# A change to a kernel

A Trainium2 kernel in raw Bass. Each change is traced through the code before it is run; then its result is given, and at the end why.

## The inputs

From the reference program:

~~~python
kernel_name = 'mk_prb_d1_jaxref_r4_5be171'
~~~

The reference program's inputs, by name, type and shape:

~~~text
L0_attn_x: float32 [8, 512, 256]
L0_attn_WQ: float32 [256, 256]
L0_attn_WK: float32 [256, 256]
L0_attn_WV: float32 [256, 256]
L0_attn_WO: float32 [256, 256]
L0_ffn_Wq: float32 [16, 256, 64]
L0_ffn_Wk: float32 [16, 256, 64]
L0_ffn_Wv: float32 [16, 8, 256, 64]
L0_ffn_Wo: float32 [16, 8, 64, 256]
L0_ffn_Wsel_v: float32 [16, 8, 256]
L0_ffn_Wsel_o: float32 [16, 8, 256]
L0_ffn_ln1_g: float32 [256]
L0_ffn_ln1_b: float32 [256]
L0_ffn_ln2_g: float32 [256]
L0_ffn_ln2_b: float32 [256]
L0_ffn_W1: float32 [256, 1024]
L0_ffn_b1: float32 [1024]
L0_ffn_W2: float32 [1024, 256]
L0_ffn_b2: float32 [256]
~~~

## The kernel

This version passes the check below. Parts that the changes do not touch are left out, as marked.

~~~python
from contextlib import ExitStack
import concourse.bass as bass
from concourse import mybir
B, S, D = 8, 512, 256
H = 16
CA = D // H
P, E = 64, 8
F = 1024
NROT = 32
HALF = NROT // 2
EPS = 1e-5
NP = 128
TT = S // NP
KC = D // NP
FC = F // NP
# ... lines 16 to 22 stand in the diff
SIG_ONE = 17.4
PAIRS = B * HP
SLOTS = 8
# ... lines 26 to 64 stand in the diff
        return kind in (INNER, LAST, TAIL)
    if job[0] in AHEAD:
        return kind in (PRO, FIRST, INNER)
    return kind in (FIRST, INNER, LAST)
# ... lines 69 to 75 stand in the diff
W_BASE[LAST] = W_BASE[INNER]
W_BASE[TAIL] = W_BASE[LAST] + len(W_JOBS[LAST])
def w_at(kind, it, job):
    i = W_BASE[kind] + W_JOBS[kind].index(job)
    return i % 2, it * (NW // 2) + i // 2, it * NW + i
# ... lines 81 to 86 left out
        if kind in (FIRST, INNER, LAST):
# ... lines 88 to 92 left out
for i in range(2):
    T_BASE[PRO, i] = 0
    T_BASE[FIRST, i] = len(T_JOBS[PRO, i])
    T_BASE[INNER, i] = T_BASE[LAST, i] = T_BASE[FIRST, i] + len(T_JOBS[FIRST, i]) - NT[i]
# ... lines 97 to 110 stand in the diff
        def sb(name, shape, dt=f32):
            return ctx.enter_context(nc.sbuf_tensor(name, shape, dt))
        def sem(name):
            return ctx.enter_context(nc.semaphore(name))
        ident_sb = sb("ident_sb", [NP, NP])
# ... lines 116 to 118 left out
        rank_sb = sb("rank_sb", [NP, E])
        b1_sb = sb("b1_sb", [NP, FC])
        zero_hb = sb("zero_hb", [NP, S], bf16)
        primer = sb("primer", [1, 8])
# ... lines 123 to 125 left out
        wq_l = sb("wq_l", [NP, KC, NPROJ], f32r)
        wv_h = sb("wv_h", [NP, 2, KC, S], f32r)
        wv_l = sb("wv_l", [NP, 2, KC, S], f32r)
        wo_h = sb("wo_h", [NP, E, D], f32r)
        wo_l = sb("wo_l", [NP, E, D], f32r)
# ... lines 131 to 136 stand in the diff
        part = sb("part", [NP, 4, TT, 3, CA], bf16)
        stack = sb("stack", [NP, 4, TT, 6, CA], bf16)
        stackT = sb("stackT", [STK, 4, S], bf16)
        q_h = sb("q_h", [NP, S], f32r)
        q_l = sb("q_l", [NP, S], f32r)
        k_h = sb("k_h", [NP, S], f32r)
        k_l = sb("k_l", [NP, S], f32r)
        vm = sb("vm", [NP, 2, S])
        v_next = sb("v_next", [NP, TT, 2, P])
        v_sb = sb("v_sb", [NP, TT, 2, P])
        va_next = sb("va_next", [NP, TT, 2, CA])
# ... lines 148 to 157 left out
        u_h = sb("u_h", [NP, 2, S], f32r)
        u_l = sb("u_l", [NP, 2, S], f32r)
        a_out = sb("a_out", [4 * STRIP, S])
        stats = sb("stats", [NP, TT, 6])
        mv = sb("mv", [NP, TT, 2])
# ... lines 163 to 169 stand in the diff
        def rows_view(ap):
# ... lines 171 to 183 stand in the diff
        x_c = x_sb
        s1 = [rows_view(probs[:, 0]), rows_view(pc8[:, 4:6])]
        s1T = probs[:, 1]
        acc = rows_view(pc8[:, 6:8])
# ... lines 188 to 194 left out
        bank = [ctx.enter_context(nc.psum_tensor(f"bank{i}", [NP, S], f32)) for i in range(8)]
# ... lines 196 to 199 left out
        consts_in = sem("consts_in")
# ... lines 201 to 206 left out
        wv_split = [sem("wv_split0"), sem("wv_split1")]
        wo_split = [sem("wo_split0"), sem("wo_split1")]
        norm_step = sem("norm_step")
# ... lines 210 to 226 stand in the diff
        t_full = [sem("t_full0"), sem("t_full1")]
        t_free = [sem("t_free0"), sem("t_free1")]
        s_full = sem("s_full")
# ... lines 230 to 235 left out
        v_ready = sem("v_ready")
# ... lines 237 to 252 left out
        c_full = {n: sem("c_full_" + n) for n in ("w0", "w1", "y0", "y1", "f0", "f1", "z0", "z1")}
        c_free = {n: sem("c_free_" + n) for n in ("w0", "w1", "y0", "y1", "f0", "f1", "z0", "z1")}
# ... lines 255 to 264 left out
        def wo_at(b):
            return 2 * b + 2 if b < B - 1 else 2 * b + 1
        block = ctx.enter_context(nc.Block())
# ... lines 268 to 274 stand in the diff
            def load_wv(p, j):
                sp.dma_start(st[:, j], wv[bass.ds(p, 1), :, j].rearrange("o q c -> (o q) c")).then_inc(st_in[j], 16)
            def load_wo(p, j):
                sp.dma_start(st[:, j], wo[bass.ds(p, 1), :, j].rearrange("o q c -> (o q) c")).then_inc(st_in[j], 16)
            def load_x_rows(b):
                sp.dma_start(x_sb[b % 2], x_v[b]).then_inc(xa_in[b % 2], 16)
            for b in range(2):
                load_x_rows(b)
# ... lines 283 to 318 stand in the diff
                for g in range(2):
# ... lines 320 to 328 stand in the diff
                    sp.wait_ge(wq_split, p + 1)
                    load_wq(p + 1)
                    for j in range(2):
                        sp.wait_ge(wo_split[j], p + 1)
                        load_wv(p + 1, j)
# ... lines 334 to 340 stand in the diff
                        load_wo(p + 1, j)
# ... lines 342 to 363 stand in the diff
            def ends(p):
                body(p, B - 2, INNER, before=(p, B - 3), after=(p + 1, 0), weights=True)
                body(p, B - 1, INNER, before=(p, B - 2), after=(p + 1, 1), more=True)
            body(0, 0, FIRST, after=(0, 2))
# ... lines 368 to 377 left out
            sp.wait_ge(stack_ready, PAIRS)
            sp.wait_ge(qk_high, 2 * PAIRS)
            sp.dma_start(rows_sb, rows).then_inc(c_in, 16)
            sp.wait_ge(v_ready, 8 * PAIRS)
            sp.dma_start(w_out_sb, w_out).then_inc(c_in, 16)
# ... lines 383 to 415 left out
        def _(pool):
# ... lines 417 to 419 left out
            nc.gpsimd.memset(va[:, :, :, CA:CA + 1], 1.0).then_inc(zeroed, 1)
            pool.wait_ge(zeroed, 3)
            def halves(high, low, src, zeros, step, done):
                nc.gpsimd.tensor_tensor(high, src, zeros, ALU.add).then_inc(wsplit_step, 1)
                pool.wait_ge(wsplit_step, step)
                nc.gpsimd.tensor_tensor(low, src, high.bitcast(f32), ALU.subtract).then_inc(done, 1)
# ... lines 426 to 429 left out
            def split_wv(p, j):
                pool.wait_ge(st_in[j], 32 * p + 16)
                halves(wv_h[:, j], wv_l[:, j], st[:, j].rearrange("q (k n) -> q k n", k=KC),
                       zero_hb[:, None, :].to_broadcast([NP, KC, S]), 5 * p + 2 + j, wv_split[j])
            def split_wo(p, j):
                pool.wait_ge(st_in[j], 32 * p + 32)
                es = slice(j * E // 2, (j + 1) * E // 2)
                halves(wo_h[:, es].rearrange("q (a e) d -> q a (e d)", a=2), wo_l[:, es].rearrange("q (a e) d -> q a (e d)", a=2),
# ... lines 438 to 446 stand in the diff
                split_x(b)
                if b in early:
                    early[b]()
            def body(kind, it, p=None, wv_next=False, wo_now=False):
                n = it + 1 if kind != PRO else 0
                def step(k):
                    pool.wait_ge(pool_step, n * 5 + k)
                def proj_done():
                    for t in (TT - 2, TT - 1):
                        at, prior, _ = w_at(kind, it, ("P", t))
                        pool.wait_ge(w_free[at], prior + 1)
# ... lines 458 to 465 left out
                def do(job):
# ... lines 467 to 481 left out
                    elif name == "RD":
# ... lines 483 to 485 left out
                        nc.gpsimd.tensor_tensor(rden_w[:].rearrange("q t j c -> q (t j) c"), rden[:].rearrange("q t j -> q (t j)").unsqueeze(2).to_broadcast([NP, TT * 2, P]),
                                                zero_hb[:].rearrange("q (t c) -> q t c", c=P), ALU.add).then_inc(rden_wide, 1)
                    elif name == "RP":
# ... lines 489 to 494 left out
                        nc.gpsimd.tensor_tensor(rot[:, 3], c, cos, ALU.mult).then_inc(pool_step, 1)
                    elif name == "RS":
                        step(1)
                        nc.gpsimd.tensor_tensor(a, rot[:, 0], rot[:, 1], ALU.subtract)
                        nc.gpsimd.tensor_tensor(c, rot[:, 2], rot[:, 3], ALU.add).then_inc(rope_ready, 1)
                    elif name == "PA":
                        nc.gpsimd.tensor_tensor(part[:, :, :, 0, :], src, zeros, ALU.add).then_inc(pool_step, 1)
                        step(2)
                        nc.gpsimd.tensor_tensor(rest, src, part[:, :, :, 0, :], ALU.subtract).then_inc(pool_step, 1)
                    elif name == "PB":
                        step(3)
                        nc.gpsimd.tensor_tensor(part[:, :, :, 1, :], rest, zeros, ALU.add).then_inc(pool_step, 1)
# ... lines 507 to 513 stand in the diff
                                                zero_hb[:, 0:6 * TT * CA].rearrange("q (g s c) -> q g s c", s=3, c=CA), ALU.add)
                        nc.gpsimd.tensor_copy(sq[:, :, 3:5, :], pq[:, :, 1:2, :].to_broadcast([NP, 2 * TT, 2, CA]))
                        nc.gpsimd.tensor_copy(sq[:, :, 5, :], pq[:, :, 2, :])
                    elif name == "SK":
# ... lines 518 to 520 left out
                for s in range(SLOTS):
# ... lines 522 to 525 left out
                    if wo_now and s == SLOTS - 2:
                        pool.wait_ge(o_done, (it - 1) * E + E // 2)
                        split_wo(p, 0)
                if wo_now:
                    pool.wait_ge(o_done, it * E)
# ... lines 531 to 553 left out
            for b in range(B):
                pool.wait_ge(acc_ready, b + 1)
                nc.gpsimd.tensor_tensor(acc, acc, rows_sb[:, 2:3, :].to_broadcast([NP, TT, D]), ALU.mult).then_inc(fin_step, 1)
                pool.wait_ge(fin_step, 2 * b + 1)
                nc.gpsimd.tensor_tensor(acc, acc, rows_sb[:, 3:4, :].to_broadcast([NP, TT, D]), ALU.add).then_inc(fin_step, 1)
# ... lines 559 to 561 left out
                    pool.wait_ge(out_stored, 16 * b)
                else:
                    pool.wait_ge(rden_out, 16)
# ... lines 565 to 605 stand in the diff
                    for lhs, rhs in ((lh, rh), (lh, rl), (ll, rh)):
                        n += 1
                        last = nc.tensor.matmul(out, lhs, rhs, start=n == 1, stop=n == 3 * len(chunks))
                return last
            def scores(s, n, first=False):
# ... lines 611 to 614 left out
                if s % 2 == 0:
                    for i, (q, k) in enumerate(((q_h, k_h), (q_h, k_l), (q_l, k_h))):
                        for j in range(2):
                            rows_j = slice(j * P, (j + 1) * P)
                            mm = nc.tensor.matmul(sbank[j][:], q[rows_j, qs], k[rows_j, :], start=i == 0, stop=i == 2)
                            if i == 2:
                                mm.then_inc(s_full, 1)
# ... lines 622 to 625 left out
            def body(kind, it):
                n = it + 1 if kind != PRO else 0
                of = it if kind == TAIL else it - 1
                def w_bank(job):
                    at, prior, _ = w_at(kind, it, job)
# ... lines 631 to 637 left out
                def turn(s):
                    for j in range(2):
                        o = t_bank(j, ("turn", s))
                        pe.wait_ge(exp_done, it * UNITS + 2 * s + j + 1)
                        for c in range(TT if s % 2 == 0 else s // 2 + 1):
                            mm = nc.tensor.transpose(o[:, c * NP:(c + 1) * NP], probs[:, s % 2, j, c * NP:(c + 1) * NP], ident_sb[:])
# ... lines 644 to 781 left out
            def turn_y(b):
                for i in range(2):
                    o = c_bank(f"y{i}", b)
                    for t in (2 * i, 2 * i + 1):
                        for k in range(KC):
                            mm = nc.tensor.transpose(o[:, (t % 2) * D + k * NP:(t % 2) * D + (k + 1) * NP], y_sb[:, b, k, t * NP:(t + 1) * NP], ident_sb[:])
                    mm.then_inc(c_full[f"y{i}"], 1)
            def turn_s1(b):
                pe.wait_ge(s1_ready, b + 1)
                for k in range(KC):
                    o = c_bank(f"w{k}", s1T_at(b))
                    for t in range(TT):
                        mm = nc.tensor.transpose(o[:, t * NP:(t + 1) * NP], s1[b % 2][:, t, k * NP:(k + 1) * NP], ident_sb[:])
                    mm.then_inc(c_full[f"w{k}"], 1)
            def hidden(b, f):
# ... lines 797 to 800 left out
                for k in range(KC):
                    mm = nc.tensor.matmul(o[:], w1_sb[:, k, f * NP:(f + 1) * NP], s1T[:, k, :], start=k == 0, stop=k == KC - 1)
                mm.then_inc(c_full[f"f{f % 2}"], 1)
            def rows_of(name, at, lhs, w, chunks):
                for i in range(2):
                    o = c_bank(f"{name}{i}", at)
                    for t in (2 * i, 2 * i + 1):
                        for k in range(chunks):
                            mm = nc.tensor.matmul(o[:, (t % 2) * D:(t % 2 + 1) * D], lhs[:, k, t * NP:(t + 1) * NP], w[:, k, :], start=k == 0, stop=k == chunks - 1)
                    mm.then_inc(c_full[f"{name}{i}"], 1)
# ... lines 811 to 813 left out
            for b in range(B):
# ... lines 815 to 822 left out
                rows_of("z", b, hT, w2_sb, FC)
                pe.wait_ge(aT_ready, b + 1)
# ... lines 825 to 867 stand in the diff
                    act.wait_ge(nmax_ready, n * UNITS + 2 * s + j + 1)
                    kw = {"accum_out": den[:, qt, j:j + 1]} if s % 2 == 0 else {}
                    nc.scalar.activation(probs[:, s % 2, j, 0:w], sbank[j][:, 0:w], ACT.Exp, bias=nmax[:, 2 * s + j:2 * s + j + 1], **kw).then_inc(exp_done, 1)
            def body(kind, it):
                n = it + 1 if kind != PRO else 0
                of = it if kind == TAIL else it - 1
                def turned(s):
                    qt = s // 2
                    m = TT if s % 2 == 0 else qt + 1
                    dst = pt_e if s % 2 == 0 else pt_c
                    for j in range(2):
                        act.wait_ge(t_full[j], t_at(kind, it, j, ("turn", s)) + 1)
                        nc.scalar.activation(dst[:, j, 0:m, qt * NP:(qt + 1) * NP], tbank[j][:, 0:m * NP].rearrange("q (c m) -> q c m", m=NP),
                                             ACT.Copy).then_inc(t_free[j], 1)
                def w_filled(job):
                    at, prior, total = w_at(kind, it, job)
                    act.wait_ge(w_full, total + 1)
                    return wbank[at], w_free[at]
                def do(job):
                    name, i = job
                    if name == "P":
# ... lines 889 to 895 stand in the diff
                    elif name == "SO":
                        act.wait_ge(t_full[i], t_at(kind, it, i, ("ST", i)) + 1)
                        nc.scalar.activation(stackT[:, 2 * i:2 * i + 2, :], tbank[i].bitcast(bf16)[0:STK, :].rearrange("q (g s) -> q g s", g=2),
                                             ACT.Copy, scale=(CA ** -0.5, 1.0)[i]).then_inc(t_free[i], 1)
                    elif name == "AT":
                        o, free = w_filled(job)
                        nc.scalar.activation(oo[:, 0], o[:], ACT.Copy).then_inc(free, 1)
                    elif name == "AC":
                        o, free = w_filled(job)
                        act.wait_ge(a_stored, 32 * of + 16)
                        nc.scalar.activation(a_out[:], o[:], ACT.Copy).then_inc(free, 1)
                    else:
                        act.wait_ge(u_ready, of * E + i + 1)
                        act.wait_ge(o_done, of * E + i - 1) if kind == TAIL or i > 1 else None
                        nc.scalar.activation(u_h[:, i % 2], uf[:, i % 2], ACT.Copy).then_inc(uh_done, 1)
# ... lines 911 to 930 left out
            def s1_out(b):
                for k in range(KC):
                    act.wait_ge(c_full[f"w{k}"], s1T_at(b) + 1)
                    nc.scalar.activation(s1T[:, k, :], cbank[f"w{k}"][:], ACT.Copy).then_inc(c_free[f"w{k}"], 1)
            roots(B)
            s1_out(0)
            for b in range(B):
                for f in range(FC):
# ... lines 939 to 943 left out
                    nc.scalar.activation(hT[:, f, :], cbank[f"f{f % 2}"][:], ACT.Relu, bias=b1_sb[:, f:f + 1]).then_inc(c_free[f"f{f % 2}"], 1)
                if b + 1 < B:
                    s1_out(b + 1)
# ... lines 947 to 953 stand in the diff
            def made(ins):
                nonlocal nb
                nb += 1
                ins.then_inc(norm_step, 1)
                dve.wait_ge(norm_step, nb)
            def normalize(dst, src, n):
                for t in range(TT):
                    last = nc.vector.bn_stats(stats[:, t, :], src(t))
                made(last)
                for t in range(TT):
                    last = nc.vector.bn_aggr(mv[:, t, :], stats[:, t, :])
                made(last)
                nc.vector.tensor_scalar(var[:], mv[:, :, 1], EPS, None, ALU.add).then_inc(var_ready, 1)
# ... lines 967 to 970 left out
                made(nc.vector.tensor_scalar(root[:], root[:], -0.5, 1.5, ALU.mult, ALU.add))
                made(nc.vector.tensor_tensor(rstd[:], rstd[:], root[:], ALU.mult))
                for t in range(TT):
                    last = nc.vector.tensor_scalar(dst[:, t, :], src(t), mv[:, t, 0:1], rstd[:, t:t + 1], ALU.subtract, ALU.mult)
                return last
# ... lines 976 to 1015 stand in the diff
                    dve.wait_ge(s_full, n * UNITS + 2 * s + j + 1)
                    nc.vector.tensor_reduce(nmax[:, 2 * s + j:2 * s + j + 1], sbank[j][:, 0:w], AX.X, ALU.max, negate=True).then_inc(nmax_ready, 1)
            def body(kind, it):
                n = it + 1 if kind != PRO else 0
                of = it if kind == TAIL else it - 1
                def w_filled(job):
                    at, prior, total = w_at(kind, it, job)
                    dve.wait_ge(w_full, total + 1)
                    return wbank[at], w_free[at], prior + 1
                def v_gate(i):
# ... lines 1026 to 1032 stand in the diff
                    m = vm[:, i % 2].rearrange("q (c e) -> q c e", e=E)
# ... lines 1034 to 1043 stand in the diff
                        if i == 0:
                            last = nc.vector.scalar_tensor_tensor(q_l[:], o[:], P ** -0.5, q_h.bitcast(f32)[:], ALU.mult, ALU.subtract)
                        else:
                            last = nc.vector.tensor_tensor(k_l[:], o[:], k_h.bitcast(f32)[:], ALU.subtract)
                        last.then_inc(free, 1)
                    elif name == "RECIP":
# ... lines 1050 to 1052 left out
                        nc.vector.reciprocal(rden[:].rearrange("q t j -> q (t j)"), den[:].rearrange("q t j -> q (t j)")).then_inc(rden_ready, 1)
                    elif name == "ON":
                        _, free, count = w_filled(("AT", 0))
                        dve.wait_ge(free, count)
                        r = t_at(kind, it, 0, ("R", 0)) + 1
                        dve.wait_ge(t_full[0], r)
                        nc.vector.tensor_tensor(oo[:, 1], oo[:, 0], tbank[0][:], ALU.mult).then_inc(t_free[0], 1)
# ... lines 1060 to 1066 left out
                    else:
                        dve.wait_ge(o_done, of * E + E)
                        b = (it + 7) & 7 if kind == INNER else of % B
                        for k in range(KC):
                            y = y_sb[:, bass.ds(b, 1), k, :].rearrange("q o s -> q (o s)")
                            last = nc.vector.tensor_tensor(y, ybank[k][:], y, ALU.add)
# ... lines 1073 to 1115 left out
            for b in range(B):
# ... lines 1117 to 1130 left out
                for i in range(2):
                    dve.wait_ge(c_full[f"w{i}"], wo_at(b) + 1)
                    last = nc.vector.tensor_tensor(x_c[b % 2][:, 2 * i:2 * i + 2, :], cbank[f"w{i}"][:].rearrange("q (t d) -> q t d", t=2), x_c[b % 2][:, 2 * i:2 * i + 2, :], ALU.add)
                    last.then_inc(c_free[f"w{i}"], 1)
                dve.wait_ge(c_free["w1"], wo_at(b) + 1)
                nc.vector.memset(primer[:, 6:7], 0.0).then_inc(resid_ready, 1)
def kernel(**inputs):
# ... lines 1138 to 1142 left out
    a = {k: np.asarray(v) for k, v in inputs.items()}
    def chunks(w):
        return np.ascontiguousarray(w.reshape(-1, NP, w.shape[1]).transpose(1, 0, 2))
    f = "L0_ffn_"
    cols = []
# ... lines 1148 to 1158 stand in the diff
    ang = np.arange(S, dtype=np.float32)[:, None] * inv[None, :]
    rope = np.stack([np.cos(ang), np.sin(ang)]).astype(np.float32).reshape(2, TT, NP, HALF).transpose(2, 0, 1, 3)
    bf = ml_dtypes.bfloat16
# ... lines 1162 to 1168 stand in the diff
    }
    arrays = {k: np.ascontiguousarray(v) for k, v in arrays.items()}
    nc = bacc.Bacc("TRN2", target_bir_lowering=False, num_devices=1)
    args = [nc.dram_tensor("in_" + k, v.shape, mb.dt.from_np(v.dtype), kind="ExternalInput").ap() for k, v in arrays.items()]
# ... lines 1173 to 1176 left out
~~~

## The check

Each version is built for the chip and then run in the instruction-level simulator with its race detector on. The run must end, and the outputs must be finite and agree with the reference within bounds. A version can fail by a data race, a semaphore race, a deadlock, NaN or inf, wrong values, a read of memory that it has not written, or a refusal by the build. The simulator fills memory that was never written with NaN and refuses most reads of bytes that still belong to an earlier tile.

## Change 1, to the kernel above

~~~diff
--- before.py
+++ after.py
@@ -16,7 +16,8 @@
 HP = H // 2
 NQK = 4 * P
 NA = 6 * CA
-NPROJ = NQK + NA
+NG = 4 * E
+NPROJ = NQK + NA + NG
 STK = 6 * CA
 STRIP = 2 * CA
 BIG = 1e30
@@ -26,39 +27,39 @@
 UNITS = 2 * SLOTS
 PRO, FIRST, INNER, LAST, TAIL = range(5)
 BEHIND = ("R", "AT", "AC", "ON", "U", "UH", "UL", "J", "YA")
-AHEAD = ("P", "V", "QK", "ST", "QH", "QL", "SO", "RP", "RS", "PA", "PB", "VN", "SQ", "SK")
-PE_FILL = [[("R", 0), ("AT", 0), ("AC", 0)],
-           [("P", 0), ("P", 1), ("P", 2), ("P", 3)],
-           [("J", 0), ("V", 0), ("V", 1)],
-           [("J", 1), ("V", 2), ("J", 2)],
-           [("V", 3), ("J", 3), ("V", 4)],
-           [("J", 4), ("V", 5), ("J", 5)],
-           [("QK", 0), ("QK", 1), ("V", 6), ("J", 6)],
-           [("ST", 0), ("ST", 1), ("V", 7), ("J", 7)]]
-ACT_FILL = [[("AT", 0), ("AC", 0)],
-            [("UH", 0), ("P", 0), ("P", 1), ("UH", 1), ("P", 2), ("P", 3)],
+AHEAD = ("P", "V", "QK", "ST", "QH", "QL", "SO", "RP", "RS", "PA", "PB", "VN", "SQ", "SK", "EX", "CH")
+PE_FILL = [[("AT", 0), ("R", 0), ("P", 0)],
+           [("AC", 0), ("P", 1), ("P", 2), ("J", 0), ("P", 3)],
+           [("J", 1), ("J", 2)],
+           [("V", 0), ("J", 3), ("V", 1)],
+           [("V", 2), ("J", 4), ("V", 3)],
+           [("QK", 0), ("QK", 1), ("J", 5), ("V", 4)],
+           [("V", 5), ("J", 6), ("V", 6)],
+           [("V", 7), ("ST", 0), ("ST", 1), ("J", 7)]]
+ACT_FILL = [[("AT", 0), ("P", 0)],
+            [("AC", 0), ("UH", 0), ("P", 1), ("P", 2), ("UH", 1), ("P", 3), ("EX", 0)],
             [("UH", 2)],
             [("UH", 3)],
-            [("UH", 4), ("UH", 5)],
+            [("UH", 4)],
+            [("QH", 0), ("QH", 1), ("UH", 5)],
             [("UH", 6)],
-            [("QH", 0), ("QH", 1), ("UH", 7)],
-            [("SO", 0), ("SO", 1)]]
+            [("SO", 0), ("SO", 1), ("UH", 7)]]
 DVE_FILL = [[("ON", 0), ("U", 0)],
             [("U", 1)],
-            [("V", 0), ("U", 2), ("V", 1)],
-            [("V", 2), ("U", 3)],
-            [("V", 3), ("U", 4), ("U", 5), ("V", 4)],
-            [("V", 5), ("U", 6)],
-            [("QL", 0), ("QL", 1), ("U", 7), ("V", 6), ("RECIP", 0)],
-            [("V", 7), ("YA", 0)]]
-POOL_FILL = [[],
-             [("VC", 0), ("VA", 0), ("UL", 0), ("UL", 1)],
-             [("RP", 0), ("UL", 2)],
-             [("RS", 0), ("UL", 3), ("PA", 0)],
-             [("PB", 0), ("UL", 4), ("UL", 5)],
-             [("SQ", 0), ("UL", 6)],
-             [("VN", 0), ("SK", 0), ("UL", 7)],
-             [("RD", 0)]]
+            [("U", 2), ("CH", 0)],
+            [("CH", 1), ("V", 0), ("U", 3), ("V", 1)],
+            [("V", 2), ("U", 4), ("V", 3)],
+            [("QL", 0), ("QL", 1), ("V", 4), ("U", 5)],
+            [("V", 5), ("U", 6), ("RECIP", 0), ("V", 6)],
+            [("V", 7), ("U", 7), ("YA", 0)]]
+POOL_FILL = [[("VC", 0)],
+             [("UL", 0), ("VA", 0), ("UL", 1)],
+             [("UL", 2), ("RP", 0)],
+             [("UL", 3), ("RS", 0), ("PA", 0)],
+             [("UL", 4), ("PB", 0), ("VN", 0)],
+             [("SQ", 0), ("UL", 5)],
+             [("SK", 0), ("UL", 6), ("RD", 0)],
+             [("UL", 7)]]
 V_ORDER = [(0, 0), (0, 1), (1, 0), (1, 1), (0, 2), (0, 3), (1, 2), (1, 3)]
 def present(kind, job):
     if job[0] in BEHIND:
@@ -69,7 +70,8 @@
 def fill(kind, table, s):
     return [j for j in table[s] if present(kind, j)]
 def fills(kind, table):
-    return [j for s in range(SLOTS) for j in fill(kind, table, s)]
+    jobs = [j for s in range(SLOTS) for j in fill(kind, table, s)]
+    return sorted(jobs, key=lambda j: j[0] in ("QK", "ST", "QH", "QL", "SO")) if kind == PRO else jobs
 W_JOBS = {k: [j for j in fills(k, PE_FILL) if j[0] in ("AT", "AC", "P", "V", "QK")] for k in range(5)}
 NW = len(W_JOBS[INNER])
 W_BASE = {PRO: 0, FIRST: len(W_JOBS[PRO]), INNER: len(W_JOBS[PRO]) + len(W_JOBS[FIRST]) - NW}
@@ -97,14 +99,13 @@
     T_BASE[TAIL, i] = T_BASE[LAST, i] + len(T_JOBS[LAST, i])
 def t_at(kind, it, bank, job):
     return it * NT[bank] + T_BASE[kind, bank] + T_JOBS[kind, bank].index(job)
-def build(nc, x, wqk, wv, wo, wsel, w_out, w1, w2, b1, rows, ident, ident_h, mask, rope, rank, out):
+def build(nc, x, wqk, wv, wo, w_out, w1, w2, b1, rows, ident, ident_h, mask, rope, rank, out):
     f32, bf16, f32r = mybir.dt.float32, mybir.dt.bfloat16, mybir.dt.float32r
     ALU, ACT, AX = mybir.AluOpType, mybir.ActivationFunctionType, mybir.AxisListType
     x_v = x.rearrange("b (t p) d -> b p t d", p=NP)
     out_v = out.rearrange("b (t p) d -> b p t d", p=NP)
     xs_d = nc.dram_tensor("xs_d", (B, 2, NP, S * KC), f32).ap()
-    gv_d = nc.dram_tensor("gv_d", (HP, B, NP, TT * 2 * E), f32).ap()
-    go_d = nc.dram_tensor("go_d", (B, HP, 2, E, S), f32).ap()
+    go_d = nc.dram_tensor("go_d", (PAIRS, 2, E, S), f32).ap()
     a_d = nc.dram_tensor("a_d", (B, 2, HP, 2, STRIP, S), f32).ap()
     rden_d = nc.dram_tensor("rden_d", (B, H, S), f32).ap()
     with ExitStack() as ctx:
@@ -131,6 +132,8 @@
         xx = sb("xx", [NP, 2, 2, KC, S // 2], f32r)
         y_sb = sb("y_sb", [NP, B, KC, S])
         gv = sb("gv", [NP, TT, 2, E])
+        go_rows = sb("go_rows", [NP, TT * 2 * E])
+        go_turned = sb("go_turned", [NP, TT * 2 * E])
         go = sb("go", [NP, E, S])
         raw = sb("raw", [NP, TT, NPROJ])
         rot = sb("rot", [NP, 4, TT, 4, HALF])
@@ -163,7 +166,7 @@
         var = sb("var", [NP, TT])
         root = sb("root", [NP, TT])
         rstd = sb("rstd", [NP, TT])
-        best = sb("best", [NP, TT, 2 * H])
+        best = sb("best", [NP, TT * 4])
         rest = rot[:, 0].rearrange("q t g c -> q g t c")
         pe8 = pt_e[:].rearrange("q j t s -> q (j t) s")
         pc8 = pt_c[:].rearrange("q j t s -> q (j t) s")
@@ -171,13 +174,9 @@
             return ap.rearrange("q a (c n) -> q (a c) n", n=D)
         x_sb = [rows_view(pc8[:, 2 * i:2 * i + 2]) for i in range(2)]
         xn = [rows_view(pc8[:, 4 + 2 * i:6 + 2 * i]) for i in range(2)]
-        logit = [rows_view(go[:, 2 * i:2 * i + 2]) for i in range(2)]
-        sig, level = rows_view(go[:, 4:6]), rows_view(go[:, 6:8])
-        pick, two = rows_view(pe8[:, 0:2]), rows_view(pe8[:, 2:4])
-        gv_out = pe8[:, 4].rearrange("q (p t n) -> q p t n", p=HP, t=TT)
-        go_out = pe8[:, 5].rearrange("q (t n) -> q t n", t=TT)
-        goT_out = pe8[:, 6]
-        wsel_sb = vm[:, 0].rearrange("q (k n) -> q k n", k=KC)
+        x_high = [(q_h[:], k_h[:]), (u_h[:, 0], u_h[:, 1])]
+        x_low = [(q_l[:], k_l[:]), (u_l[:, 0], u_l[:, 1])]
+        level, one, two, odds = (vm[:, i // 2, i % 2 * (S // 2):i % 2 * (S // 2) + TT * NG].rearrange("q (t n) -> q t n", t=TT) for i in range(4))
         w1_sb = go[:, 0:4].rearrange("q (k a) s -> q k (a s)", k=KC)
         w2_sb = go[:, 4:8].rearrange("q a (c n) -> q (a c) n", n=D)
         hT = pe8
@@ -210,17 +209,17 @@
         xn_ready = sem("xn_ready")
         var_ready = sem("var_ready")
         root_ready = sem("root_ready")
-        a_full = [sem(f"a_full{i}") for i in range(5)]
-        a_free = [sem(f"a_free{i}") for i in range(5)]
+        a_full = [sem(f"a_full{i}") for i in range(4)]
+        a_free = [sem(f"a_free{i}") for i in range(4)]
+        a_step = sem("a_step")
         xh_ready = sem("xh_ready")
         xl_ready = sem("xl_ready")
-        sig_ready = sem("sig_ready")
-        gates_ready = sem("gates_ready")
-        xs_out = sem("xs_out")
-        gv_stored = sem("gv_stored")
+        xs_out = [sem("xs_out0"), sem("xs_out1")]
+        x_in = [sem("x_in0"), sem("x_in1")]
+        odds_ready = sem("odds_ready")
+        choose_step = sem("choose_step")
+        go_ready = sem("go_ready")
         go_stored = sem("go_stored")
-        x_in = [sem("x_in0"), sem("x_in1")]
-        gv_in = sem("gv_in")
         go_in = [sem("go_in0"), sem("go_in1")]
         w_full = sem("w_full")
         w_free = [sem("w_free0"), sem("w_free1")]
@@ -268,7 +267,7 @@
         @block.sync
         def _(sp):
             for dst, src in ((ident_sb[:], ident), (ident_hb[:], ident_h), (mask_sb[:], mask), (rope_sb[:], rope),
-                             (rank_sb[:], rank), (b1_sb[:], b1), (wsel_sb, wsel)):
+                             (rank_sb[:], rank), (b1_sb[:], b1)):
                 sp.dma_start(dst, src).then_inc(consts_in, 16)
             def load_wq(p):
                 sp.dma_start(wq_st[:], wqk[bass.ds(p, 1)].rearrange("o q c -> (o q) c")).then_inc(wq_in, 16)
@@ -283,36 +282,33 @@
             load_wq(0)
             for j in range(2):
                 load_wv(0, j)
-            def store_gates(b):
-                sp.wait_ge(gates_ready, b + 1)
-                sp.dma_start(gv_d[:, b].rearrange("p q c -> q p c"), gv_out.rearrange("q p t n -> q p (t n)")).then_inc(gv_stored, 16)
-                sp.wait_ge(a_free[4], b + 1)
-                sp.dma_start(go_d[b].rearrange("p j e s -> (p j e) s"), goT_out).then_inc(go_stored, 16)
             for b in range(B):
                 if b + 2 < B:
                     sp.wait_ge(xn_ready, b + 1)
-                    sp.wait_ge(a_full[1], b + 1)
                     load_x_rows(b + 2)
                 sp.wait_ge(xl_ready, b + 1)
-                sp.dma_start(xs_d[b].rearrange("h q c -> q h c"), xx.bitcast(f32)[:].rearrange("q h l k c -> q h (l k c)")).then_inc(xs_out, 16)
-                if b > 0:
-                    store_gates(b - 1)
+                for k in range(KC):
+                    for i, part_x in enumerate((x_high, x_low)):
+                        sp.dma_start(xs_d[b, :, :, (2 * i + k) * S // 2:(2 * i + k + 1) * S // 2].rearrange("h q c -> q h c"),
+                                     part_x[b % 2][k].bitcast(f32).rearrange("q (h c) -> q h c", h=2)).then_inc(xs_out[b % 2], 16)
                 if b == 1:
                     for j in range(2):
                         sp.wait_ge(wv_split[j], 1)
                         load_wo(0, j)
-            store_gates(B - 1)
-            sp.wait_ge(xs_out, 16 * B)
-            sp.wait_ge(gv_stored, 16 * B)
-            sp.wait_ge(go_stored, 16 * B)
+            for i in range(2):
+                sp.wait_ge(xs_out[i], 64 * B // 2)
             def load_x(b, half):
                 sp.dma_start(xx.bitcast(f32)[:, half].rearrange("q l k c -> q (l k c)"), xs_d[bass.ds(b, 1), half].rearrange("o q c -> (o q) c")).then_inc(x_in[half], 16)
-            def load_gv(p, b):
-                sp.dma_start(gv[:].rearrange("q t j e -> q (t j e)"), gv_d[bass.ds(p, 1), bass.ds(b, 1)].rearrange("o r q c -> (o r q) c")).then_inc(gv_in, 16)
-            def load_go(p, b, half):
+            def store_go(n):
+                sp.wait_ge(go_ready, n + 1)
+                for a in range(4):
+                    sp.dma_start(go_d[bass.ds(n, 1)].rearrange("o j e (u v a c) -> (o v) (j e) u a c", u=2, v=2, a=4)[:, :, :, a, :],
+                                 go_turned[a * 32:(a + 1) * 32, :].rearrange("q (u c) -> q u c", u=2)).then_inc(go_stored, 16)
+            def load_go(n, half):
                 es = slice(half * E // 2, (half + 1) * E // 2)
+                sp.wait_ge(go_stored, n * 64 + 64)
                 for j in range(2):
-                    sp.dma_start(go[j * P:(j + 1) * P, es, :], go_d[bass.ds(b, 1), bass.ds(p, 1), j, es, :].rearrange("o r e s -> (o r) e s").to_broadcast([P, E // 2, S])).then_inc(go_in[half], 16)
+                    sp.dma_start(go[j * P:(j + 1) * P, es, :], go_d[bass.ds(n, 1), j, es, :].to_broadcast([P, E // 2, S])).then_inc(go_in[half], 16)
             def store_a(p, b, kind, it):
                 at, prior, _ = w_at(kind, it, ("AC", 0))
                 sp.wait_ge(w_free[at], prior + 1)
@@ -320,9 +316,6 @@
                     sp.dma_start(a_d[bass.ds(b, 1), g, bass.ds(p, 1)].rearrange("o r j c s -> (o r j c) s"), a_out[2 * g * STRIP:2 * (g + 1) * STRIP, :]).then_inc(a_stored, 16)
             def v_full(kind, it, i):
                 sp.wait_ge(w_full, w_at(kind, it, ("V", i))[2] + 1)
-            def v_gated(kind, it):
-                at, prior, _ = w_at(kind, it, ("V", 7))
-                sp.wait_ge(w_free[at], prior + 1)
             def body(p, b, kind, before=None, after=None, weights=False, more=False):
                 it = p * B + b
                 if weights:
@@ -334,7 +327,7 @@
                 if before is not None:
                     store_a(*before, kind, it)
                     sp.wait_ge(u_ready, it * E - E // 2)
-                load_go(p, b, 0)
+                load_go(it, 0)
                 if more:
                     for j in range(2):
                         sp.wait_ge(wv_split[j], p + 2)
@@ -342,22 +335,19 @@
                 if after is not None:
                     v_full(kind, it, 3)
                     load_x(after[1], 0)
+                    v_full(kind, it, 7)
+                    load_x(after[1], 1)
                 if before is not None:
                     sp.wait_ge(u_ready, it * E)
-                load_go(p, b, 1)
-                if after is not None:
-                    v_full(kind, it, 7)
-                    load_x(after[1], 1)
-                    v_gated(kind, it)
-                    load_gv(*after)
+                load_go(it, 1)
+                if kind != LAST:
+                    store_go(it + 1)
             for half in range(2):
                 load_x(0, half)
-            load_gv(0, 0)
+            store_go(0)
             for half in range(2):
                 v_full(PRO, 0, 4 * half + 3)
                 load_x(1, half)
-            v_gated(PRO, 0)
-            load_gv(0, 1)
             def middle(p):
                 with sp.Fori(1, B - 2) as b:
                     body(p, b, INNER, before=(p, b - 1), after=(p, b + 2))
@@ -438,9 +428,10 @@
                        st[:, j].rearrange("q (a n) -> q a n", a=2),
                        zero_hb[:, None, :].to_broadcast([NP, 2, S]), 5 * p + 4 + j, wo_split[j])
             def split_x(b):
-                pool.wait_ge(xh_ready, b + 1)
-                nc.gpsimd.tensor_tensor(xx[:, :, 1].rearrange("q h k c -> q k h c"), y_sb[:, b].rearrange("q k (h c) -> q k h c", h=2),
-                                        xx.bitcast(f32)[:, :, 0].rearrange("q h k c -> q k h c"), ALU.subtract).then_inc(xl_ready, 1)
+                for k in range(KC):
+                    pool.wait_ge(xh_ready, KC * b + k + 1)
+                    low = nc.gpsimd.tensor_tensor(x_low[b % 2][k], y_sb[:, b, k], x_high[b % 2][k].bitcast(f32), ALU.subtract)
+                low.then_inc(xl_ready, 1)
             early = {0: lambda: split_wq(0), 1: lambda: split_wv(0, 0), 2: lambda: split_wv(0, 1),
                      3: lambda: split_wo(0, 0), 4: lambda: split_wo(0, 1)}
             for b in range(B):
@@ -507,7 +498,7 @@
                         step(4)
                         nc.gpsimd.tensor_tensor(part[:, :, :, 2, :], rest, part[:, :, :, 1, :], ALU.subtract).then_inc(pool_step, 1)
                     elif name == "VN":
-                        nc.gpsimd.tensor_copy(va_next[:].rearrange("q t j c -> q t (j c)"), raw[:, :, NQK + 4 * CA:])
+                        nc.gpsimd.tensor_copy(va_next[:].rearrange("q t j c -> q t (j c)"), raw[:, :, NQK + 4 * CA:NQK + NA])
                     elif name == "SQ":
                         step(5)
                         nc.gpsimd.tensor_tensor(sq[:, :, 0:3, :], pq[:, :, 0:1, :].to_broadcast([NP, 2 * TT, 3, CA]),
@@ -565,41 +556,21 @@
                 nc.gpsimd.tensor_tensor(fin, acc, x_c[b % 2], ALU.add).then_inc(fin_ready, 1)
         @block.tensor
         def _(pe):
-            pe.wait_ge(consts_in, 7 * 16)
+            pe.wait_ge(consts_in, 6 * 16)
             pe.wait_ge(zeroed, 3)
             def turn_in(b):
                 pe.wait_ge(xn_ready, b + 1)
                 for k in range(KC):
-                    if b > 0:
-                        pe.wait_ge(a_free[k], b)
+                    i = b % 2 * KC + k
+                    if b > 1:
+                        pe.wait_ge(a_free[i], b // 2)
                     for t in range(TT):
-                        mm = nc.tensor.transpose(bank[k][:, t * NP:(t + 1) * NP], xn[b % 2][:, t, k * NP:(k + 1) * NP], ident_sb[:])
-                    mm.then_inc(a_full[k], 1)
-            def gate_logits(b):
-                for k in range(KC):
-                    pe.wait_ge(a_free[k], b + 1)
-                for i in range(2):
-                    if b > 0:
-                        pe.wait_ge(a_free[2 + i], b)
-                    for t in (2 * i, 2 * i + 1):
-                        for k in range(KC):
-                            mm = nc.tensor.matmul(bank[2 + i][:, (t % 2) * D:(t % 2 + 1) * D], y_sb[:, b, k, t * NP:(t + 1) * NP], wsel_sb[:, k, :], start=k == 0, stop=k == KC - 1)
-                    mm.then_inc(a_full[2 + i], 1)
-            def turn_gates(b):
-                pe.wait_ge(gates_ready, b + 1)
-                if b > 0:
-                    pe.wait_ge(a_free[4], b)
-                for t in range(TT):
-                    mm = nc.tensor.transpose(bank[4][:, t * NP:(t + 1) * NP], go_out[:, t, :], ident_sb[:])
-                mm.then_inc(a_full[4], 1)
+                        mm = nc.tensor.transpose(bank[i][:, t * NP:(t + 1) * NP], xn[b % 2][:, t, k * NP:(k + 1) * NP], ident_sb[:])
+                    mm.then_inc(a_full[i], 1)
             for b in range(B):
                 turn_in(b)
-                gate_logits(b)
-                if b > 0:
-                    turn_gates(b - 1)
-            turn_gates(B - 1)
             for free in a_free:
-                pe.wait_ge(free, B)
+                pe.wait_ge(free, B // 2)
             def three(out, chunks):
                 n = 0
                 for lh, ll, rh, rl in chunks:
@@ -825,43 +796,25 @@
                 rows_of("w", wo_at(b), aT, w_out_sb, KC)
         @block.scalar
         def _(act):
-            act.wait_ge(consts_in, 7 * 16)
+            act.wait_ge(consts_in, 6 * 16)
             nc.scalar.activation(primer[:, 0:1], ident_sb[0:1, 0:1], ACT.Copy).then_inc(a_stored, 16)
             def roots(n):
                 act.wait_ge(var_ready, n + 1)
                 nc.scalar.activation(root[:], var[:], ACT.Sqrt).then_inc(root_ready, 1)
             def turned_in(b):
-                if b > 0:
-                    act.wait_ge(xs_out, 16 * b)
+                if b > 1:
+                    act.wait_ge(xs_out[b % 2], 64 * (b // 2))
                 for k in range(KC):
-                    act.wait_ge(a_full[k], b + 1)
-                    nc.scalar.activation(y_sb[:, b, k, :], bank[k][:], ACT.Copy)
-                    last = nc.scalar.activation(xx[:, :, 0, k, :], bank[k][:].rearrange("q (h c) -> q h c", h=2), ACT.Copy)
-                    last.then_inc(a_free[k], 1)
-                act.wait_ge(a_free[1], b + 1)
-                nc.scalar.activation(primer[:, 1:2], ident_sb[0:1, 0:1], ACT.Copy).then_inc(xh_ready, 1)
-            def logits_out(b):
-                for i in range(2):
-                    act.wait_ge(a_full[2 + i], b + 1)
-                    nc.scalar.activation(logit[b % 2][:, 2 * i:2 * i + 2, :], bank[2 + i][:].rearrange("q (t n) -> q t n", t=2), ACT.Copy).then_inc(a_free[2 + i], 1)
-                act.wait_ge(a_free[3], b + 1)
-                if b > 0:
-                    act.wait_ge(gates_ready, b)
-                nc.scalar.activation(sig, logit[b % 2], ACT.Sigmoid).then_inc(sig_ready, 1)
-            def gates_out(b):
-                act.wait_ge(a_full[4], b + 1)
-                if b > 0:
-                    act.wait_ge(go_stored, 16 * b)
-                nc.scalar.activation(goT_out, bank[4][:], ACT.Copy).then_inc(a_free[4], 1)
-            roots(0)
+                    i = b % 2 * KC + k
+                    act.wait_ge(a_full[i], b // 2 + 1)
+                    nc.scalar.activation(y_sb[:, b, k, :], bank[i][:], ACT.Copy).then_inc(a_step, 1)
+                    act.wait_ge(a_step, KC * b + k + 1)
+                    nc.scalar.activation(x_high[b % 2][k], bank[i][:], ACT.Copy).then_inc(a_free[i], 1)
+                    act.wait_ge(a_free[i], b // 2 + 1)
+                    nc.scalar.activation(primer[:, 1:2], ident_sb[0:1, 0:1], ACT.Copy).then_inc(xh_ready, 1)
             for b in range(B):
-                if b + 1 < B:
-                    roots(b + 1)
+                roots(b)
                 turned_in(b)
-                logits_out(b)
-                if b > 0:
-                    gates_out(b - 1)
-            gates_out(B - 1)
             def exps(s, n):
                 qt, w = s // 2, S if s % 2 == 0 else (s // 2 + 1) * NP
                 for j in range(2):
@@ -889,7 +842,15 @@
                         o, free = w_filled(job)
                         if i == 0 and kind != PRO:
                             act.wait_ge(stack_ready, n)
+                            act.wait_ge(go_ready, n)
                         nc.scalar.activation(raw[:, i, :], o[:, 0:NPROJ], ACT.Copy).then_inc(free, 1)
+                    elif name == "EX":
+                        for t in range(TT):
+                            at, prior, _ = w_at(kind, it, ("P", t))
+                            act.wait_ge(w_free[at], prior + 1)
+                        if kind != PRO:
+                            act.wait_ge(v_ready, 8 * n)
+                        nc.scalar.activation(odds, raw[:, :, NQK + NA:], ACT.Exp, scale=-1.0).then_inc(odds_ready, 1)
                     elif name == "QH":
                         o, _ = w_filled(("QK", i))
                         nc.scalar.activation((q_h, k_h)[i][:], o[:], ACT.Copy, scale=(P ** -0.5, 1.0)[i]).then_inc(qk_high, 1)
@@ -947,7 +908,7 @@
                 roots(B + 2 * b + (2 if b + 1 < B else 1))
         @block.vector
         def _(dve):
-            dve.wait_ge(consts_in, 7 * 16)
+            dve.wait_ge(consts_in, 6 * 16)
             dve.wait_ge(zeroed, 3)
             nc.vector.memset(primer[:, 2:3], 0.0).then_inc(y_free, 1)
             nb = 0
@@ -976,40 +937,12 @@
             def norm_in(b):
                 dve.wait_ge(xa_in[b % 2], 16 * (b // 2) + 16)
                 if b > 1:
-                    dve.wait_ge(a_full[1], b - 1)
+                    dve.wait_ge(a_full[b % 2 * KC + 1], b // 2)
                 normalize(xn[b % 2], lambda t: x_sb[b % 2][:, t, :], b).then_inc(xn_ready, 1)
-            def choose(b):
-                for i in range(2):
-                    dve.wait_ge(a_free[2 + i], b + 1)
-                scores8 = level.rearrange("q t (g e) -> q (t g) e", e=E)
-                one = pick.rearrange("q t (g e) -> q (t g) e", e=E)
-                other = two.rearrange("q t (g e) -> q (t g) e", e=E)
-                top = best[:].rearrange("q t g -> q (t g)")
-                wide = [NP, TT * 2 * H, E]
-                top_b = top.unsqueeze(2).to_broadcast(wide)
-                rank_b = rank_sb[:, None, :].to_broadcast(wide)
-                made(nc.vector.tensor_scalar(level, logit[b % 2], SIG_ONE, None, ALU.min))
-                for dst in (one, other):
-                    made(nc.vector.tensor_reduce(top, scores8, AX.X, ALU.max))
-                    made(nc.vector.tensor_tensor(dst, scores8, top_b, ALU.is_equal))
-                    made(nc.vector.tensor_tensor(dst, dst, rank_b, ALU.mult))
-                    made(nc.vector.tensor_reduce(top, dst, AX.X, ALU.max))
-                    made(nc.vector.tensor_tensor(dst, dst, top_b, ALU.is_equal))
-                    if dst is one:
-                        made(nc.vector.scalar_tensor_tensor(level, pick, -BIG, level, ALU.mult, ALU.add))
-                made(nc.vector.tensor_tensor(pick, pick, two, ALU.add))
-                dve.wait_ge(sig_ready, b + 1)
-                if b > 0:
-                    dve.wait_ge(gv_stored, 16 * b)
-                    dve.wait_ge(a_full[4], b)
-                nc.vector.tensor_tensor(gv_out.rearrange("q p t n -> q t p n"), sig[:, :, 0:H * E].rearrange("q t (p n) -> q t p n", p=HP),
-                                        pick[:, :, 0:H * E].rearrange("q t (p n) -> q t p n", p=HP), ALU.mult)
-                nc.vector.tensor_tensor(go_out, sig[:, :, H * E:], pick[:, :, H * E:], ALU.mult).then_inc(gates_ready, 1)
-            norm_in(0)
             for b in range(B):
-                if b + 1 < B:
-                    norm_in(b + 1)
-                choose(b)
+                norm_in(b)
+            CHOOSE = 17
+            n_c = 0
             def row_max(s, n):
                 w = S if s % 2 == 0 else (s // 2 + 1) * NP
                 for j in range(2):
@@ -1026,7 +959,6 @@
                     j, t = V_ORDER[i]
                     o, free, count = w_filled(("V", i))
                     if i == 0:
-                        dve.wait_ge(gv_in, 16 * n + 16)
                         if kind != PRO:
                             dve.wait_ge(vc_ready, 2 * n)
                     g = gv[:, t, j:j + 1, :].to_broadcast([NP, P, E])
@@ -1034,10 +966,51 @@
                     nc.vector.tensor_tensor(m, o[:].rearrange("q (c e) -> q c e", e=E), g, ALU.mult).then_inc(free, 1)
                     dve.wait_ge(free, count)
                     nc.vector.tensor_reduce(v_next[:, t, j, :], m, AX.X, ALU.add).then_inc(v_ready, 1)
+                def choose(half):
+                    nonlocal n_c
+                    n_c = half * CHOOSE // 2
+                    def step(ins):
+                        nonlocal n_c
+                        n_c += 1
+                        ins.then_inc(choose_step, 1)
+                        dve.wait_ge(choose_step, n * CHOOSE + n_c)
+                    def groups(ap):
+                        return ap.rearrange("q t (g e) -> q t g e", e=E)
+                    top = best[:].rearrange("q (t g) -> q t g", t=TT)
+                    top_b = top.unsqueeze(3).to_broadcast([NP, TT, 4, E])
+                    rank_b = rank_sb[:, None, None, :].to_broadcast([NP, TT, 4, E])
+                    def first_best(dst):
+                        step(nc.vector.tensor_reduce(top, groups(level), AX.X, ALU.max))
+                        step(nc.vector.tensor_tensor(groups(dst), groups(level), top_b, ALU.is_equal))
+                        step(nc.vector.tensor_tensor(groups(dst), groups(dst), rank_b, ALU.mult))
+                        step(nc.vector.tensor_reduce(top, groups(dst), AX.X, ALU.max))
+                        step(nc.vector.tensor_tensor(groups(dst), groups(dst), top_b, ALU.is_equal))
+                    if half == 0:
+                        for t in (TT - 2, TT - 1):
+                            at, prior, _ = w_at(kind, it, ("P", t))
+                            dve.wait_ge(w_free[at], prior + 1)
+                        step(nc.vector.tensor_scalar(level, raw[:, :, NQK + NA:], SIG_ONE, None, ALU.min))
+                        first_best(one)
+                        step(nc.vector.scalar_tensor_tensor(level, one, -BIG, level, ALU.mult, ALU.add))
+                        dve.wait_ge(odds_ready, n + 1)
+                        step(nc.vector.tensor_scalar(odds, odds, 1.0, None, ALU.add))
+                        assert n_c == CHOOSE // 2, n_c
+                        return
+                    first_best(two)
+                    step(nc.vector.tensor_tensor(one, one, two, ALU.add))
+                    step(nc.vector.reciprocal(odds, odds))
+                    step(nc.vector.tensor_tensor(gv[:].rearrange("q t j e -> q t (j e)"), odds[:, :, 0:2 * E], one[:, :, 0:2 * E], ALU.mult))
+                    step(nc.vector.tensor_tensor(go_rows[:].rearrange("q (t n) -> q t n", t=TT), odds[:, :, 2 * E:], one[:, :, 2 * E:], ALU.mult))
+                    if kind != PRO:
+                        dve.wait_ge(go_stored, 64 * n)
+                    nc.vector.transpose(go_turned[:], go_rows[:]).then_inc(go_ready, 1)
+                    assert n_c == CHOOSE, n_c
                 def do(job):
                     name, i = job
                     if name == "V":
                         v_gate(i)
+                    elif name == "CH":
+                        choose(i)
                     elif name == "QL":
                         o, free, _ = w_filled(("QK", i))
                         dve.wait_ge(qk_high, 2 * n + i + 1)
@@ -1148,11 +1121,11 @@
     for h in range(0, H, 2):
         cols.append(np.concatenate(
             [a[f + "Wq"][h], a[f + "Wq"][h + 1], a[f + "Wk"][h], a[f + "Wk"][h + 1]]
-            + [a["L0_attn_" + w][:, h * CA:(h + 2) * CA] for w in ("WQ", "WK", "WV")], axis=1))
+            + [a["L0_attn_" + w][:, h * CA:(h + 2) * CA] for w in ("WQ", "WK", "WV")]
+            + [a[f + w][h:h + 2].reshape(2 * E, D).T for w in ("Wsel_v", "Wsel_o")], axis=1))
     wqk = np.stack([chunks(c).reshape(NP, KC * NPROJ) for c in cols])
     wv = a[f + "Wv"].reshape(HP, 2, E, KC, NP, P).transpose(0, 4, 1, 3, 5, 2).reshape(HP, NP, 2, KC * P * E)
     wo = a[f + "Wo"].reshape(HP, 2, E, P, D).transpose(0, 1, 3, 2, 4).reshape(HP, NP, 2, E // 2 * D)
-    wsel = chunks(np.concatenate([a[f + "Wsel_v"].reshape(H * E, D), a[f + "Wsel_o"].reshape(H * E, D)]).T)
     rows = np.stack([a[f + n] for n in ("ln1_g", "ln1_b", "ln2_g", "ln2_b", "b2")])
     rows = np.ascontiguousarray(np.broadcast_to(rows, (NP, 5, D)))
     inv = np.float32(10000.0) ** (-np.arange(HALF, dtype=np.float32) / np.float32(HALF))
@@ -1162,7 +1135,7 @@
     mask = np.where(np.arange(NP)[None, :] > np.arange(NP)[:, None], -BIG, 0.0).astype(bf)
     rank = np.broadcast_to(np.arange(E, 0, -1, dtype=np.float32), (NP, E))
     arrays = {
-        "x": a["L0_attn_x"], "wqk": wqk, "wv": wv, "wo": wo, "wsel": wsel, "w_out": chunks(a["L0_attn_WO"]),
+        "x": a["L0_attn_x"], "wqk": wqk, "wv": wv, "wo": wo, "w_out": chunks(a["L0_attn_WO"]),
         "w1": chunks(a[f + "W1"]), "w2": chunks(a[f + "W2"]), "b1": np.ascontiguousarray(a[f + "b1"].reshape(FC, NP).T),
         "rows": rows, "ident": np.eye(NP, dtype=np.float32), "ident_h": np.eye(NP).astype(bf), "mask": mask,
         "rope": rope, "rank": rank,
~~~

### Trace

1. The diff, in order.
   - Constants: `NG = 4 * E` = 32, so `NPROJ` = 256+96+32 = 384.
   - Job tables: `AHEAD` gains `EX` and `CH`; all four `*_FILL` tables are reordered; `fills` sorts for PRO only.
   - DRAM: `gv_d` goes, `go_d` becomes per pair.
   - SBUF: `go_rows` and `go_turned` are added and `best` shrinks; `x_high`/`x_low` live in q/k/u buffers; `level, one, two, odds` live in `vm`.
   - Semaphores: `a_full`/`a_free` 5→4; new `a_step`, `odds_ready`, `choose_step`, `go_ready`; `xs_out` is a pair.
   - SP: the xs stores are split in four, `store_go` is added, `load_go` waits `go_stored`, the gv load goes.
   - Pool: `split_x` per k, `VN` slice bounded.
   - PE/ACT/DVE preludes: gate work removed, banks 0-3 alternate.
   - ACT: `EX`. DVE: `choose(half)`. Host: wsel columns folded into `wqk`.

2. Shapes of the projection. One P output is 384 fp32 columns, inside a 512-column PSUM bank. `raw[:, :, NQK + NA:]` has 32 columns per t, and TT*NG = 128 columns fit each 256-column quarter of `vm`. Net SBUF growth is raw 512 B + three weight tiles of 256 B + 512 B − 448 B, about 1.3 KiB. The full total cannot be formed from the printed lines.

3. Constants count. Six DMAs now feed `consts_in`, and the waits are `6 * 16`. These agree.

4. Prelude ring. For b=2, bank 0: PE waits `a_free[0] >= 1`, given by ACT after b=0. ACT waits `xs_out[0] >= 64*1`, which is four stores of 16 for b=0. Batch b=2's stores cannot be issued before `xl_ready` for b=2, which needs that ACT write, so no later increment fills the count. `norm_in(2)` waits `a_full[1] >= 1`, so xn[0] has been read. `split_x` waits `KC*b+k+1`, and ACT adds one per k. The order holds.

5. Gate step counts. Half 0 has 1+5+1+1 = 8 steps and 17//2 = 8. Half 1 has 5+1+1+2 = 9, ending at 17. Both asserts hold, and each read-after-write on the Vector engine has a wait, which the Trainium skill's VectorE page says a DRAIN does not replace.

6. Does `odds` collide with V products in `vm[:, 1]`? ACT waits `v_ready >= 8 * n`, so all reduces of earlier pairs are complete. V1 of this pair overwrites `odds` only after the waited step that makes `go_rows`. That question is settled by those waits.

7. Transposed gates. A 32x32 block transpose gives go_turned[a*32 + v*16 + je, u*32 + c] = the gate at token (2u+v)*128 + a*32 + c. The store's `(u v a c)` view, plane a, is [2,16,2,32] against source [32,2,32]. The elements run in the same order and both have 2048. The ranks differ; whether the builder takes that is not shown. Counts: four DMAs give 64 per pair, and `load_go` waits n*64+64. `store_go(it+1)` is issued only after that wait, so the stores do not mix.

8. Does the SP order close a cycle? Body it: load_go half 0, x loads on V3 and V7, `u_ready >= it*E`, load_go half 1, `store_go(it+1)` waiting `go_ready >= it+2`. That comes from CH 1 in DVE slot 3 of body it, which waits `go_stored >= 64*(it+1)`, met by stores issued by the end of SP body it-1. SP's order closes no ring by itself.

9. Now the job tables, since each engine runs in order. First trip, kind PRO: no J or U is present, and the sort is stable, so PE gives P0-3, V0-7, QK and DVE takes CH, V0-7, QL. It matches. FIRST (it=0): J and U are in `BEHIND`, so they are absent. PE slot 5 is QK0, QK1, V4, and DVE slot 5 is QL0, QL1, V4. It runs.

10. INNER, it=1, with BEHIND present. W_JOBS order is AT, P0, AC, P1, P2, P3, V0, V1, V2, V3, QK0, QK1, V4, V5, V6, V7, so NW=16.
    - Slot 0: PE AT, R, P0; ACT AT, P0; DVE ON, U0. Fine.
    - Slot 1: PE AC, P1, P2, J0, P3. J0 needs UH0 and UL0, both from U0 of slot 0. ACT UH1 sits before P3 but needs only U1, which DVE gives in slot 1. Fine.
    - Slot 2: PE J1, J2; DVE U2, then CH0. CH0 waits P3 freed and `odds_ready`, which ACT gives at the end of slot 1. Fine.
    - Slot 3: PE V0, J3, V1; DVE CH1, V0, U3, V1. U3 precedes V1 as J3 does. Fine.
    - Slot 4: PE V2, J4, V3; DVE V2, U4, V3. Same pattern.

11. Slot 5 is different. PE: `[("QK", 0), ("QK", 1), ("J", 5), ("V", 4)]`. DVE: `[("QL", 0), ("QL", 1), ("V", 4), ("U", 5)]`. Can DVE's V4 finish before J5? DVE V4 does `dve.wait_ge(w_full, total + 1)`. For it=1, W_BASE[INNER] = 14+14-16 = 12, V4 has index 12, so i=24 and total = 16+24 = 40. The wait needs w_full 41, which is PE's V4 matmul. The count stands at 40 after QK1, and J fills no W bank.

12. What does J5 need? It multiplies u_h/u_l for expert 5. ACT makes u_h with `act.wait_ge(u_ready, of * E + i + 1)`, here 0*8+6 = 6. DVE has given U0..U4, so u_ready is 5, and U5 is queued behind V4. PE's own wait lines for J are left out, but J's operand is produced by UH5/UL5; the UH guard `o_done >= of*E + i - 1` confirms that J(i) consumes buffer i%2 of expert i. Without a wait there, J5 would be a race in every passing version.

13. The ring: PE J5 waits UH5/UL5; UH5 waits U5; U5 is behind DVE V4; DVE V4 waits w_full 41; that matmul is behind PE J5. Is there any reordering that breaks it? `fills` sorts only when kind == PRO, and `fill` keeps table order. The TensorE page says matmuls stay in program order, and VectorE is strict FIFO. No escape is seen. The old table had U5 in slot 4, ahead of J5 in slot 5, so this ring is new.

14. Remaining slots. Slot 6: PE V5, J6, V6 against V5, U6, RECIP, V6, consistent. Slot 7: V7, ST, J7 against V7, U7, consistent. QK in slot 5 overwrites q_h through QH, safe only if scores(6) is issued earlier; those lines are left out.

15. Weighing. The preludes, PRO and FIRST should run; the first INNER body should stop in slot 5 on every schedule, with PE, ACT, Pool and DVE all waiting. The rank mismatch in the store is the lesser, unproved risk of a build refusal. The forecast is a deadlock.

Verdict before the run: it deadlocks (chance of passing: 6 in 100).

### Result

The version deadlocked.

~~~text
DeadlockException: Deadlock detected!
simulate(): machine quiescent with 10 timeline(s) still parked — deadlock:
  Core 0: ACT waits for DVE, DVE waits for PE, PE waits for ACT.
  The program has branches, so an instruction said to be still to come may never run.
  Core 0: ACT is stuck at I-4469 (EventSemaphore, just before kernel.py:871): u_ready (Sem156) is 5 and must be >= 6. DVE I-5300 (TensorTensor, kernel.py:1039) adds 1 on each pass of its loop, and DVE is stuck in that loop at I-5486; 23 more instructions would add to it.
  Core 0: DVE is stuck at I-5486 (TensorTensor, kernel.py:966): w_full (Sem138) is 40 and must be >= 41. PE I-2520 (Matmult, kernel.py:663) adds 1 on each pass of its loop, and PE is stuck in that loop at I-2819; 19 more instructions would add to it.
  Core 0: PE is stuck at I-2819 (EventSemaphore, just before kernel.py:685): uh_done (Sem157) is 5 and must be >= 6. ACT I-4350 (Activation, kernel.py:871) adds 1 on each pass of its loop, and ACT is stuck in that loop at I-4469; 23 more instructions would add to it.
  Core 0: SP is stuck at I-6362 (FusedRegOps, just before kernel.py:301): w_full (Sem138) i
~~~

## Trying a fix

Step 13's ring: ACT's UH5 has `u_ready` 5 and needs 6; DVE's V4 has `w_full` 40 and needs 41; PE's J5 has `uh_done` 5 and needs 6. The SP line is cut. U5 must precede V4 in `DVE_FILL`, matching slots 3 and 4.

~~~diff
--- before.py
+++ after.py
@@ -50,5 +50,5 @@
             [("CH", 1), ("V", 0), ("U", 3), ("V", 1)],
             [("V", 2), ("U", 4), ("V", 3)],
-            [("QL", 0), ("QL", 1), ("V", 4), ("U", 5)],
+            [("QL", 0), ("QL", 1), ("U", 5), ("V", 4)],
             [("V", 5), ("U", 6), ("RECIP", 0), ("V", 6)],
             [("V", 7), ("U", 7), ("YA", 0)]]
~~~

U5 now raises `u_ready` to 6 before DVE waits for V4, so UH5 and J5 can proceed and PE reaches the V4 matmul. PE's job order, and so every W and T bank count, is unchanged. Slots 6 and 7 agree in the printed tables. The remaining risk is a fault the ring hid: the earlier overwrite of `q_h` against scores(6), or the later loop and tail bodies. The printed waits make a pass likely. Chance of passing: 80 in 100.

The patched version passed the check.

The run confirms that the simulator's machine no longer stops and that no later loop or tail body fails; a chip was not tried. The patch cures the ring and gives up nothing of the change beyond the order of two DVE jobs. The try's "U5 must precede V4" is too strong: moving `("V", 4)` ahead of `("J", 5)` in `PE_FILL` should also open the ring, untested. That T counts stay unchanged rests on the left-out `T_JOBS` lines.

## Why change 1 failed

The deciding rule comes from the code: outside PRO, each engine takes its jobs in table order. The Trainium skill's PSUM page adds that VectorE's queue is strict FIFO and that matmuls start in program order.

Before the change, DVE slot 4 held `("U", 5), ("V", 4)`, and PE's V4 stood in slot 4, ahead of J5 in slot 5. A chip would hang too (not run), since the waits can never be met.

The trace in hindsight. Steps 11 to 13 decided it and hold, with step 10's `NW` = 16.

Step 12 inferred PE's wait from J's operand, since those lines are left out; the message confirms it.

The rank doubt of step 7 is settled by the program having been built, and the patched version passes with the same store. That pass also covers, in the simulator, step 14's doubt about overwriting `q_h`, since the patch leaves the QK placement alone.

To carry over. When per-engine job tables are reordered, compare slot by slot every pair of engines that feed each other, directly or through a third engine, as DVE feeds PE through ACT here. A consumer's wait placed ahead of the job that its producer's queue needs first closes a ring, and the check must use a body in which both job families are present.
